# A change to a kernel

A Trainium2 kernel in raw Bass. Each change is traced through the code before it is run; then its result is given, and at the end why.

## The inputs

The reference program's inputs, by name, type and shape:

~~~text
x: float32 [4, 256, 256]
ctx_768: float32 [4, 4096, 192]
L0_xattn_Wq: float32 [256, 1024]
L0_xattn_Wk: float32 [192, 1024]
L0_xattn_Wv: float32 [192, 1024]
L0_xattn_Wo: float32 [1024, 256]
L0_xattn_bo: float32 [256]
L0_attn_q_w: float32 [256, 256]
L0_attn_k_w: float32 [256, 256]
L0_attn_v_w: float32 [256, 256]
L0_attn_Wq: float32 [16, 16, 16]
L0_attn_Wk: float32 [16, 16, 16]
L0_attn_g_w: float32 [256, 256]
L0_attn_g_b: float32 [256]
L0_attn_base_decay_logits: float32 [16, 16]
L0_attn_out_w: float32 [256, 256]
L0_attn_out_b: float32 [256]
L0_attn_ln_g: float32 [256]
L0_attn_ln_b: float32 [256]
L0_ffn_gate_w: float32 [8, 256]
L0_ffn_w1: float32 [8, 256, 256]
L0_ffn_b1: float32 [8, 256]
L0_ffn_w2: float32 [8, 256, 256]
L0_ffn_b2: float32 [8, 256]
L0_ffn_w3: float32 [8, 256, 256]
L0_ffn_b3: float32 [8, 256]
L0_ffn_sw1: float32 [512, 256]
L0_ffn_sw2: float32 [512, 256]
L0_ffn_sw3: float32 [256, 512]
~~~

## The kernel

This version passes the check below. Parts that the changes do not touch are left out, as marked.

~~~python
import concourse.bass as bass
from concourse import mybir
from contextlib import ExitStack
F32 = mybir.dt.float32
F32R = mybir.dt.float32r
ALU = mybir.AluOpType
ACT = mybir.ActivationFunctionType
AX = mybir.AxisListType
P = 128
DM = 256
ROWS = 256
RT = ROWS // P
KEYS = 4096
CTX = 192
HEADS = 16
DH = 64
CH = 512
NC = KEYS // CH
KT = CH // P
QH = 4
NG = HEADS // QH
EPS = 1e-5
MROW = 64
M2 = 96
def cross_attention(nc, nb, top, d):
    ctx = ExitStack()
    with ctx:
        def sb(name, shape, dt=F32):
            return ctx.enter_context(nc.sbuf_tensor(name, shape, dt))
        def sem(name):
            return ctx.enter_context(nc.semaphore(name))
        x1, ident, ones = top["x1"], top["ident"], top["ones"]
        NR = nb * RT
        C = sb("C", [P, 3, KEYS], F32R)
        craw = sb("craw", [P, 2, CH])
        KH = sb("KH", [P, 2, NC, CH], F32R)
        KL = sb("KL", [P, 2, NC, CH], F32R)
        V = sb("V", [P, NC * KT, QH * DH])
        PR = sb("PR", [P, 2, KT * ROWS])
        acc = sb("acc", [P, 2, KT * ROWS])
        wk = sb("wk", [P, 2, 4, P], F32R)
        wv = sb("wv", [P, 4, QH * DH], F32R)
        wq = sb("wq", [P, 2, 2, P])
        wo = sb("wo", [P, 2, 2, DM])
        Q1 = sb("Q1", [P, 2, 2, ROWS], F32R)
        Q2 = sb("Q2", [P, 2, 2, ROWS], F32R)
        qs = sb("qs", [P, ROWS])
        qh = sb("qh", [P, ROWS], F32R)
        amx = sb("amx", [P, 2, RT, NC])
        nmx = sb("nmx", [P, 2, RT])
        accf = sb("accf", [P, 2, ROWS])
        Ot = sb("Ot", [P, 2, ROWS])
        rl = sb("rl", [P, 2 * RT])
        zero = sb("zero", [P, 1])
        warm = sb("warm", [P, 1])
        xnT = sb("xnT_sb", [P, 2, ROWS])
        bo = sb("bo_sb", [P, DM])
        st6, mv, rs = sb("st6", [P, NR, 6]), sb("mv", [P, NR, 2]), sb("rs", [P, NR])
        flat = lambda t: t.rearrange("p a n -> p (a n)")
        xin = flat(PR[:, :, :]).rearrange("p (r n) -> p r n", n=DM)[:, 0:NR, :]
        raw = flat(V[:, :, :])
        rawk, rawv = raw[:, 0:2048], raw[:, 2048:4096]
# ... lines 63 to 75 stand in the diff
        wo_in = [sem(f"wo_in{i}") for i in range(2)]
        wv_in = sem("wv_in")
        k_ps, k_hi, k_lo = sem("k_ps"), sem("k_hi"), sem("k_lo")
        a_ps, a_max = sem("a_ps"), sem("a_max")
        s_ps, p_ready, pv_done = sem("s_ps"), sem("p_ready"), sem("pv_done")
        acc_done, fold_done = sem("acc_done"), sem("fold_done")
        o_sb = sem("o_sb")
        l_ps, rl_ready, out_ps, x_added = sem("l_ps"), sem("rl_ready"), sem("out_ps"), sem("x_added")
        q_ps, q_sb, q_hi, q_ready = sem("q_ps"), sem("q_sb"), sem("q_hi"), sem("q_ready")
        m_ready, m_ps, m_row = sem("m_ready"), sem("m_ps"), sem("m_row")
        v_ps, v_sb = sem("v_ps"), sem("v_sb")
        ln = norm_sems(sem, "n1")
        HS = 2 * 2 * NC
        V_JOB = {}
        for u in range(2 * NC):
            t = 18 + 9 * u // 5
            V_JOB[t % HS] = (u, t < HS)
        V_FIRST = sum(late for _, late in V_JOB.values())
        def loops(eng, quad):
            with eng.Fori(0, nb) as b:
                with eng.Fori(0, NG - 1) as g:
                    quad(b * NG + g, b, g, False)
                quad(b * NG + (NG - 1), b, NG - 1, True)
        block = ctx.enter_context(nc.Block())
        @block.sync
        def _(sp):
            def load_ctx(b, c, buf):
                sp.dma_start(crawb[buf], d["ctx"][bass.ds(b, 1), c].rearrange("o p t n -> p (o t) n")).then_inc(craw_in[buf], 16)
            def load_wk(p, slot):
                sp.dma_start(wk[:, slot, :, :].bitcast(F32), d["wk_split"][bass.ds(p, 1)].rearrange("o p t m -> p (o t) m")).then_inc(wk_in[slot], 16)
            def load_wq(p, slot):
                sp.dma_start(wq[:, slot, :, :], d["wq"][bass.ds(p, 1)].rearrange("o p t m -> p (o t) m")).then_inc(wq_in[slot], 16)
            def load_wo(p, slot):
                sp.dma_start(wo[:, slot, :, :], d["wo"][bass.ds(p, 1)].rearrange("o p h m -> p (o h) m")).then_inc(wo_in[slot], 16)
            def load_wv(g):
                sp.dma_start(wv[:].bitcast(F32), d["wv_split"][bass.ds(g, 1)].rearrange("o p t m -> p (o t) m")).then_inc(wv_in, 16)
# ... lines 112 to 146 stand in the diff
                    of_next = lambda k: (g * 2 + pi + k) % (HEADS // 2)
                    sp.wait_ge(k_ps, NC * p + NC)
                    load_wk(of_next(2), pi)
                    sp.wait_ge(q_ps, p + 1)
                    load_wq(of_next(2), pi)
                    if pi == 1:
                        sp.wait_ge(v_ps, it * 16 + 16)
                        load_wv((g + 1) % NG)
                    if last and pi == 0:
                        sp.wait_ge(q_ps, p + 2)
                        load_xnT((b + 1) % nb)
                        for c in range(NC):
                            sp.wait_ge(cready, b * NC + NC + c)
                            load_ctx((b + 1) % nb, c, 0)
                    sp.wait_ge(out_ps, 2 * p + 3)
                    load_wo(of_next(1), (pi + 1) % 2)
            loops(sp, quad)
        @block.tensor
        def _(pe):
            bank = lambda r: ps[:, r % 4, :]
            pe.wait_ge(c_in, 32)
            transpose_rows(pe, ln, NR, lambda r: x1[:, RT + r, :], bank, ident)
            pe.wait_ge(ln["t_sb"], NR)
            def split_product(out, stationary, moving):
                for i, (w, c) in enumerate([(0, 0), (0, 1), (2, 0), (1, 2), (3, 2)]):
                    mm = pe.matmul(out, stationary(w, c), moving(w, c), start=(i == 0), stop=(i == 4))
                return mm
            def project_q(slot):
                for t in range(2):
                    mm = pe.matmul(psM[:, 0:ROWS], wq[:, slot, t, :], xnT[:, t, :], start=(t == 0), stop=(t == 1))
                mm.then_inc(q_ps, 1)
            def project_k(slot, c):
                split_product(psK, lambda w, _: wk[:, slot, w, :], lambda _, k: C[:, k, c * CH:c * CH + CH]).then_inc(k_ps, 1)
            def guess(slot, h, c, before):
                for t in range(RT):
                    if before is not None:
                        pe.wait_ge(a_max, before + t - 1)
                    pe.matmul(psA[:, t, :], Q1[:, slot, h, t * P:t * P + P], KH[:, h, c, :],
                              start=True, stop=True).then_inc(a_ps, 1)
            def project_v(u):
                for k in range(2):
                    t = 2 * u + k
                    mm = split_product(psV[:, k * 256:k * 256 + 256], lambda _, c: C[:, c, t * P:t * P + P],
                                       lambda w, _: wv[:, w, :])
                mm.then_inc(v_ps, 1)
            def scores_part(part, slot, h, c, k, start=True):
                out = psS[:, k // 2, (k % 2) * ROWS:(k % 2) * ROWS + ROWS]
                if part == 0:
                    return pe.matmul(out, KH[:, h, c, k * P:k * P + P], Q1[:, slot, h, :], start=start, stop=False, skip_group_check=True)
                return pe.matmul(out, KL[0:M2, h, c, k * P:k * P + P], Q2[0:M2, slot, h, :], start=False, stop=True, skip_group_check=True)
            def scores(slot, h, c):
                for k in range(KT):
                    scores_part(0, slot, h, c, k)
                    mm = scores_part(1, slot, h, c, k)
                mm.then_inc(s_ps, 1)
            def scores_without_max(slot, h):
                for k in range(KT):
                    scores_part(0, slot, h, 0, k, start=(k % 2 == 0))
            def scores_with_max(slot, h):
                for k in range(KT):
                    mm = scores_part(1, slot, h, 0, k)
                mm.then_inc(s_ps, 1)
            def weighted_sum(hd, h, c):
                for k in range(KT):
                    half = k % 2
                    mm = pe.matmul(psO[half * DH:half * DH + DH, h * ROWS:h * ROWS + ROWS], V[:, c * KT + k, hd * DH:hd * DH + DH],
                                   PR[:, h, k * ROWS:k * ROWS + ROWS],
                                   start=(c == 0 and k < 2 and h == 0), stop=(c == NC - 1 and k >= 2), skip_group_check=True)
                mm.then_inc(pv_done, 1)
            def row_sums():
                for h in range(2):
                    for t in range(RT):
                        mm = pe.matmul(psM[:, 2 * h + t:2 * h + t + 1], accf[:, h, t * P:t * P + P], ones[:, 0:1], start=True, stop=True)
                mm.then_inc(l_ps, 1)
            def project_out(slot, h):
                for t in range(RT):
                    mm = pe.matmul(psM[:, t * DM:t * DM + DM], Ot[:, h, t * P:t * P + P], wo[:, slot, h, :], start=True, stop=True)
                mm.then_inc(out_ps, 1)
            def max_row(h):
                for t in range(RT):
                    mm = pe.matmul(psM[MROW:MROW + 1, ROWS + t * P:ROWS + t * P + P], nmx[:, h, t:t + 1], ident[:, :],
                                   start=True, stop=True)
                mm.then_inc(m_ps, 1)
            pe.wait_ge(xn_in, 16)
            pe.wait_ge(wq_in[0], 16)
            project_q(0)
            pe.wait_ge(wk_in[0], 16)
            for c in range(NC):
                pe.wait_ge(cready, c + 1)
                if c > 0:
                    pe.wait_ge(k_lo, 2 * c)
                    pe.wait_ge(k_hi, 4 * c)
                project_k(0, c)
                for u in range(2 * c, min(2 * c + 2, V_FIRST)):
                    if u == 0:
                        pe.wait_ge(wv_in, 16)
                        pe.wait_ge(wlo, 2)
                    else:
                        pe.wait_ge(v_sb, u)
                    project_v(u)
                if c > 0:
                    if c == 1:
                        pe.wait_ge(q_ready, 1)
# ... lines 250 to 256 stand in the diff
            for half in range(2):
                pe.matmul(psO[half * DH:half * DH + DH, :], V[:, 31, DH:2 * DH], PR[:, 1, 0:2 * ROWS],
                          start=True, stop=False, skip_group_check=True)
            def quad(it, b, g, last):
                for t in range(HS):
                    pi, c, h = t // (2 * NC), t % (2 * NC) // 2, t % 2
                    p, T = it * 2 + pi, it * HS + t
                    nslot = (pi + 1) % 2
                    chunk = NC * p + c
                    nchunk = chunk + NC
                    def sum_before():
                        pe.wait_ge(p_ready, T + 1)
                        u = (t - 1) % HS
                        if t > 0 and pi == 0:
                            pe.wait_ge(v_sb, it * 16 + 2 * (u % (2 * NC) // 2) + 2)
                        if t % (2 * NC) == 1:
                            pe.wait_ge(o_sb, p + 1)
                        weighted_sum(u // (2 * NC) * 2 + u % 2, u % 2, u % (2 * NC) // 2)
                    def next_keys():
                        if c == 0:
                            pe.wait_ge(wk_in[nslot], (it + 1 + pi) * 16)
                        if last and pi == 1:
                            pe.wait_ge(cready, b * NC + NC + c + 1)
                        pe.wait_ge(k_lo, 2 * nchunk)
                        project_k(nslot, c)
                    def next_guess(slot, k, n, c):
                        pe.wait_ge(k_hi, 4 * n + k + 3)
                        guess(slot, k, c, 4 * n + 2 * k)
                    def v_job():
                        u, ahead = V_JOB[t]
                        if u == 0:
                            pe.wait_ge(wv_in, (it + 1) * 16 + 16)
                        pe.wait_ge(v_sb, (it + ahead) * 16 + u)
                        project_v(u)
                    if c == 0 and h == 0:
                        pe.wait_ge(wq_in[nslot], (it + 1 + pi) * 16)
                        if last and pi == 1:
                            pe.wait_ge(xn_in, (b + 2) * 16)
                        pe.wait_ge(x_added, 4 * p + 4)
                        project_q(nslot)
                        next_guess(pi, 0, nchunk - 1, NC - 1)
                        sum_before()
                        next_guess(pi, 1, nchunk - 1, NC - 1)
                        pe.wait_ge(p_ready, T + 1)
                        scores_without_max(pi, 0)
                        pe.wait_ge(m_ready, 2 * p + 1)
                        pe.wait_ge(q_sb, p + 2)
                        max_row(0)
                        if t in V_JOB:
                            v_job()
                        pe.wait_ge(m_row, 2 * p + 1)
                        scores_with_max(pi, 0)
                    elif c == 0:
                        next_keys()
                        pe.wait_ge(m_ready, 2 * p + 2)
                        max_row(1)
                        pe.wait_ge(p_ready, T + 1)
                        scores_without_max(pi, 1)
                        pe.wait_ge(m_row, 2 * p + 2)
                        scores_with_max(pi, 1)
                        sum_before()
                    else:
                        pe.wait_ge(k_lo, 2 * chunk + h + 1)
                        pe.wait_ge(p_ready, T + 1)
                        scores(pi, h, c)
                        if h == 0:
                            if c == 1:
                                pe.wait_ge(q_ready, p + 2)
                            next_guess(nslot, 0, nchunk - 1, c - 1)
                            sum_before()
                            next_guess(nslot, 1, nchunk - 1, c - 1)
                        else:
                            next_keys()
                            sum_before()
                    if t in V_JOB and not (c == 0 and h == 0):
                        v_job()
                    if c == 2 and h == 0:
                        pe.wait_ge(fold_done, 4 * p + 4)
                        row_sums()
                    if c in (3, 4) and h == 0:
                        pe.wait_ge(rl_ready, p + 1)
                        pe.wait_ge(x_added, 4 * p + 2 * (c - 3) + 4)
                        pe.wait_ge(wo_in[nslot], (it + 1) * 16)
                        project_out(nslot, c - 3)
            loops(pe, quad)
            pairs = nb * HEADS // 2
            pe.wait_ge(p_ready, pairs * 2 * NC + 1)
            weighted_sum(QH - 1, 1, NC - 1)
            pe.wait_ge(fold_done, 4 * pairs + 4)
            pe.wait_ge(q_sb, pairs + 1)
            row_sums()
            pe.wait_ge(rl_ready, pairs + 1)
            pe.wait_ge(wo_in[1], (nb * NG + 1) * 16)
            pe.wait_ge(o_sb, pairs + 1)
            for h in range(2):
                pe.wait_ge(x_added, 4 * pairs + 2 * h + 4)
                project_out(1, h)
# ... lines 354 to 362 stand in the diff
            def keys_hi(c, h):
                own = slice(h * DH, h * DH + DH)
                act.activation(KH[own, h, c, :], psK[own], ACT.Copy).then_inc(k_hi, 1)
            def keys_hi_twice(c, before):
                for h in range(2):
                    own, other = slice(h * DH, h * DH + DH), slice((1 - h) * DH, (1 - h) * DH + DH)
                    act.wait_ge(k_hi, before + h + 1)
                    act.activation(KH[other, h, c, :], KH[own, h, c, :].bitcast(F32), ACT.Copy).then_inc(k_hi, 1)
            def scale_q():
# ... lines 372 to 394 stand in the diff
                    pi, c, h = t // (2 * NC), t % (2 * NC) // 2, t % 2
                    p, T = it * 2 + pi, it * HS + t
                    nchunk = NC * (p + 1) + c
                    if t == 0:
                        act.activation(warm[:], zero[:], ACT.Exp)
                    if c == 0 and h == 0:
                        act.wait_ge(q_ps, p + 2)
                        act.wait_ge(q_ready, p + 1)
                        scale_q()
                        act.wait_ge(m_ps, 2 * p + 2)
                        copy_max(pi, 0)
                        act.wait_ge(pv_done, T + 2)
                        act.wait_ge(out_ps, 2 * p + 1)
                        act.activation(flat(Ot[:, :, :]), psO, ACT.Copy).then_inc(o_sb, 1)
                    if c == 0 and h == 1:
                        act.wait_ge(k_ps, nchunk + 1)
                        keys_hi(c, 0)
                    act.wait_ge(s_ps, T + 1)
                    act.wait_ge(pv_done, T + 1)
                    act.wait_ge(acc_done, T + 1)
                    act.activation(PR[:, h, :], flat(psS), ACT.Exp).then_inc(p_ready, 1)
                    if c == 0 and h == 0:
                        act.wait_ge(m_ps, 2 * p + 3)
                        copy_max(pi, 1)
                    if h == 1:
                        if c > 0:
                            act.wait_ge(k_ps, nchunk + 1)
                            keys_hi(c, 0)
                        keys_hi(c, 1)
# ... lines 424 to 430 stand in the diff
            pairs = nb * HEADS // 2
            act.wait_ge(pv_done, pairs * 2 * NC + 2)
            act.wait_ge(out_ps, 2 * pairs + 1)
            act.activation(flat(Ot[:, :, :]), psO, ACT.Copy).then_inc(o_sb, 1)
        @block.vector
        def _(dve):
            def context_lo(c, buf):
                k = slice(c * CH, c * CH + CH)
                dve.tensor_tensor(C[:, 1, k], crawb[buf][:, 0, :], C[:, 0, k].bitcast(F32), ALU.subtract)
                dve.tensor_tensor(C[DH:, 2, k], crawb[buf][DH:, 1, :], C[DH:, 2, k].bitcast(F32), ALU.subtract).then_inc(cready, 1)
            def keys_lo(c, h):
                dve.tensor_tensor(KL[0:DH, h, c, :], psK[h * DH:h * DH + DH], KH[h * DH:h * DH + DH, h, c, :].bitcast(F32), ALU.subtract).then_inc(k_lo, 1)
            def chunk_max(h, c, t):
                dve.tensor_reduce(amx[:, h, t, c:c + 1], psA[:, t, :], AX.X, ALU.max).then_inc(a_max, 1)
            def negate_max(h):
                dve.tensor_reduce(nmx[:, h, :], amx[:, h, :, :], AX.X, ALU.max, negate=True).then_inc(m_ready, 1)
            def copy_v(u):
                dve.tensor_copy(flat(V[:, 2 * u:2 * u + 2, :]), psV).then_inc(v_sb, 1)
            def split_q(slot, before):
                dve.tensor_copy(qh[:], qs[:]).then_inc(q_hi, 1)
                dve.wait_ge(q_hi, before + 1)
                for h in range(2):
                    own = slice(h * DH, h * DH + DH)
                    dve.tensor_copy(Q1[0:DH, slot, h, :], qh[own, :].bitcast(F32))
# ... lines 455 to 491 stand in the diff
                for h in range(2):
                    if c > 0:
                        for t in range(RT):
                            dve.wait_ge(a_ps, 4 * (c - 1) + 2 * h + t + 1)
                            chunk_max(h, c - 1, t)
                    if c < NC - 1:
                        dve.wait_ge(k_hi, 4 * c + h + 1)
                        keys_lo(c, h)
            def quad(it, b, g, last):
                for t in range(HS):
                    pi, c, h = t // (2 * NC), t % (2 * NC) // 2, t % 2
                    p = it * 2 + pi
                    nchunk = NC * (p + 1) + c
                    if h == 0:
                        n = nchunk - 1
                        for k in range(2):
                            if c == 1:
                                dve.wait_ge(m_ready, 2 * p + 2)
                            for r in range(RT):
                                dve.wait_ge(a_ps, 4 * n + 2 * k + r + 1)
                                chunk_max(k, (c - 1) % NC, r)
                            if c == 0:
                                dve.wait_ge(a_max, 4 * n + 2 * k + 2)
                                dve.wait_ge(m_ps, 2 * p + 1)
                                negate_max(k)
                                if k == 0:
                                    for j in range(2):
                                        dve.wait_ge(k_hi, 4 * n + j + 1)
                                        keys_lo(NC - 1, j)
                    else:
                        if c == 0:
                            dve.wait_ge(q_sb, p + 2)
                            split_q((pi + 1) % 2, p + 1)
                        if c < NC - 1:
                            for j in range(2):
                                dve.wait_ge(k_hi, 4 * nchunk + j + 1)
                                keys_lo(c, j)
                    if t in V_JOB:
                        u, ahead = V_JOB[t]
                        dve.wait_ge(v_ps, (it + ahead) * 16 + u + 1)
                        copy_v(u)
                    if c == 2 and h == 0:
                        dve.wait_ge(l_ps, p + 1)
                        dve.wait_ge(x_added, 4 * p + 4)
                        dve.reciprocal(rl[:, :], psM[:, 0:2 * RT]).then_inc(rl_ready, 1)
                    if c in (3, 4) and h == 0:
                        k = c - 3
                        dve.wait_ge(rl_ready, p + 1)
                        dve.wait_ge(out_ps, 2 * p + k + 2)
                        dve.wait_ge(x_added, 4 * p + 2 * k + 4)
                        add_rows((p + NC - 1) // NC, k)
                    if last and 4 <= t < 4 + 2 * NC and h == 0:
                        k = (t - 4) // 2
                        dve.wait_ge(chi, b * NC + NC + k + 1)
                        context_lo(k, 0)
            def add_rows(slot, h):
                for t in range(RT):
# ... lines 549 to 554 stand in the diff
            dve.wait_ge(l_ps, pairs + 1)
            dve.wait_ge(x_added, 4 * pairs + 4)
            dve.reciprocal(rl[:, :], psM[:, 0:2 * RT]).then_inc(rl_ready, 1)
            dve.wait_ge(rl_ready, pairs + 1)
            for h in range(2):
                dve.wait_ge(out_ps, 2 * pairs + h + 2)
                dve.wait_ge(x_added, 4 * pairs + 2 * h + 4)
                add_rows(nb, h)
# ... lines 563 to 569 stand in the diff
                for t in range(HS):
                    pi, c, h = t // (2 * NC), t % (2 * NC) // 2, t % 2
                    p, T = it * 2 + pi, it * HS + t
                    pool.wait_ge(p_ready, T + 2)
                    if c == 0:
                        pool.wait_ge(fold_done, 4 * p + 2 * h + 2)
                        pool.tensor_tensor(acc[:, h, :], PR[:, h, :], zero[:, 0:1].to_broadcast([P, KT * ROWS]), ALU.add).then_inc(acc_done, 1)
                    else:
                        pool.wait_ge(acc_done, T + 1)
                        pool.tensor_tensor(acc[:, h, :], acc[:, h, :], PR[:, h, :], ALU.add).then_inc(acc_done, 1)
                    if c == NC - 1:
                        pool.wait_ge(acc_done, T + 3)
                        pool.tensor_tensor(acc[:, h, 0:512], acc[:, h, 0:512], acc[:, h, 512:1024], ALU.add).then_inc(fold_done, 1)
                        pool.wait_ge(fold_done, 4 * p + 2 * h + 5)
                        pool.wait_ge(l_ps, p + 1)
                        pool.tensor_tensor(accf[:, h, :], acc[:, h, 0:256], acc[:, h, 256:512], ALU.add).then_inc(fold_done, 1)
            loops(pool, quad)
def norm_sems(sem, name):
    return {k: sem(f"{name}_{k}") for k in ("stats", "mean", "var", "sqrt", "rstd", "normed", "t_ps", "t_sb")}
def norm_vector(dve, s, tiles, src, dst, st6, mv, rs, ready=None):
    for r in range(tiles):
        if ready:
            ready(r)
        dve.bn_stats(st6[:, r, :], src(r)).then_inc(s["stats"], 1)
    for r in range(tiles):
        dve.wait_ge(s["stats"], r + 1)
        dve.bn_aggr(mv[:, r, :], st6[:, r, :]).then_inc(s["mean"], 1)
    dve.wait_ge(s["mean"], tiles)
    dve.tensor_scalar(rs[:], mv[:, :, 1], EPS, None, ALU.add).then_inc(s["var"], 1)
    dve.wait_ge(s["sqrt"], 1)
    dve.reciprocal(rs[:], rs[:]).then_inc(s["rstd"], 1)
    dve.wait_ge(s["rstd"], 1)
    for r in range(tiles):
        dve.tensor_scalar(dst(r), src(r), mv[:, r, 0:1], rs[:, r:r + 1], ALU.subtract, ALU.mult).then_inc(s["normed"], 1)
def norm_sqrt(act, s, rs):
    act.wait_ge(s["var"], 1)
    act.activation(rs[:], rs[:], ACT.Sqrt).then_inc(s["sqrt"], 1)
def transpose_rows(pe, s, tiles, src, bank, ident):
    for r in range(tiles):
        pe.wait_ge(s["normed"], r + 1)
        if r >= 4:
            pe.wait_ge(s["t_sb"], r - 3)
        for t in range(2):
            mm = pe.transpose(bank(r)[:, t * P:t * P + P], src(r)[:, t * P:t * P + P], ident[:, :])
        mm.then_inc(s["t_ps"], 1)
def copy_rows(act, s, tiles, bank, dst):
    for r in range(tiles):
        act.wait_ge(s["t_ps"], r + 1)
        act.activation(dst[:, :, r * P:r * P + P], bank(r)[:, 0:2 * P].rearrange("p (t n) -> p t n", t=2), ACT.Copy).then_inc(s["t_sb"], 1)
def recurrence(nc, nb, top, d):
    x1, ident = top["x1"], top["ident"]
    NR = nb * RT
    N = nb * ROWS
    HALVES = max(1, N // 512)
    W = N // HALVES
    G = 2
    ctx = ExitStack()
    with ctx:
        def sb(name, shape, dt=F32):
            return ctx.enter_context(nc.sbuf_tensor(name, shape, dt))
        def sem(name):
            return ctx.enter_context(nc.semaphore(name))
        u = sb("u", [P, NR, DM])
        uT = sb("uT", [P, 2, N])
        w6 = sb("w6", [P, 6, 2, DM])
        bd = sb("bd", [P, 2, G, P])
        rope = sb("rope", [P, 2, W])
        gb = sb("gb", [P, G])
        dl = sb("dl", [P, G])
        dec = sb("dec", [P, G])
        seq = sb("seq", [P, N])
        dect = sb("dect", [P, G, N])
        selv = sb("selv", [P, 16, P])
        selvr = sb("selvr", [P, 16, P], F32R)
        sely = sb("sely", [P, 4, 32])
        ow = sb("ow", [P, G, DM])
        vecs = sb("vecs", [P, 3, DM])
        t1 = sb("t1", [P, 2, W])
        t2 = sb("t2", [P, 2, W])
        rot = sb("rot", [P, 2, W])
# ... lines 650 to 662 left out
        ln = norm_sems(sem, "n2")
# ... lines 664 to 688 left out
        def _(pe):
            transpose_rows(pe, ln, NR, lambda r: u[:, r, :], bank, ident)
            pe.wait_ge(ln["t_sb"], NR)
# ... lines 692 to 750 left out
        def _(act):
            norm_sqrt(act, ln, rs)
            copy_rows(act, ln, NR, bank, uT)
# ... lines 754 to 771 left out
        def _(dve):
            norm_vector(dve, ln, NR, lambda r: x1[:, RT + r, :], lambda r: u[:, r, :], st6, mv, rs)
# ... lines 774 to 812 left out
            dve.tensor_tensor(x1[:, RT:, :], u[:, :, :], x1[:, RT:, :], ALU.add).then_inc(fin, 1)
            dve.wait_ge(fin, 2)
        @block.gpsimd
        def _(pool):
# ... lines 817 to 829 left out
            pool.tensor_tensor(x1[:, RT:, :], x1[:, RT:, :], vecs[:, 2, :].unsqueeze(1).to_broadcast([P, NR, DM]), ALU.add).then_inc(fin, 1)
def experts(nc, nb, top, d, out):
    x2, ident = top["x1"], top["ident"]
    NR = nb * RT
    N = nb * ROWS
# ... lines 835 to 838 left out
    with ctx:
        def sb(name, shape, dt=F32):
            return ctx.enter_context(nc.sbuf_tensor(name, shape, dt))
        def sem(name):
            return ctx.enter_context(nc.semaphore(name))
# ... lines 844 to 849 left out
        be = sb("be", [P, 2, 3, 2])
# ... lines 851 to 872 left out
        ln = norm_sems(sem, "n4")
# ... lines 874 to 910 left out
        def _(pe):
            transpose_rows(pe, ln, NR, lambda r: w[:, r, :], bank, ident)
            pe.wait_ge(ln["t_sb"], NR)
# ... lines 914 to 931 left out
            for r in range(NR):
                if r >= 2:
                    pe.wait_ge(wm_sb, r - 1)
                pe.transpose(ps[0:2 * E, 6 + r % 2, 0:P], wm[:, r, :], ident[:, :]).then_inc(wm_ps, 1)
# ... lines 936 to 958 left out
            for r in range(NR):
# ... lines 960 to 963 left out
                for t in range(2):
                    mm = pe.transpose(ps[:, 4 + r % 4, t * P:t * P + P], yT[:, t, r * P:r * P + P], ident[:, :])
                mm.then_inc(f_ps, 1)
        @block.scalar
        def _(act):
            norm_sqrt(act, ln, rs)
            copy_rows(act, ln, NR, bank, wT)
# ... lines 971 to 994 left out
        def _(dve):
            norm_vector(dve, ln, NR, lambda r: x2[:, RT + r, :], lambda r: w[:, r, :], st6, mv, rs)
# ... lines 997 to 1057 left out
            for r in range(NR):
                dve.wait_ge(f_ps, r + 1)
                dve.tensor_tensor(w[:, r, :], ps[:, r % 4, 0:DM], x2[:, RT + r, :], ALU.add).then_inc(added, 1)
# ... lines 1061 to 1071 left out
def build(nc, nb, d, x1_out):
    top_ctx = ExitStack()
    with top_ctx:
        def sb(name, shape, dt=F32):
            return top_ctx.enter_context(nc.sbuf_tensor(name, shape, dt))
        x1 = sb("x1", [P, (nb + 1) * RT, DM])
        top = dict(x1=x1, ident=sb("ident_sb", [P, P]), ones=sb("ones_sb", [P, 1]))
        cross_attention(nc, nb, top, d)
        recurrence(nc, nb, top, d)
        experts(nc, nb, top, d, x1_out)
NB = 4
SCRATCH = {"xnT": (NB, P, 2, ROWS), "wk_split": (HEADS // 2, P, 4, P), "wv_split": (NG, P, 4, QH * DH), "wm_rows": (16, NB * ROWS)}
def layout(I, nb):
# ... lines 1085 to 1088 left out
    x, ctx = I["x"][:nb], I["ctx_768"][:nb]
    A["x"] = x.reshape(nb * RT, P, DM).transpose(1, 0, 2)
    t = ctx.transpose(0, 2, 1)
    c = np.stack([t[:, :P], np.concatenate([t[:, P:], t[:, P:]], 1)], 2)
    A["ctx"] = c.reshape(nb, P, 2, NC, CH).transpose(0, 3, 1, 2, 4)
    rows = lambda W: np.stack([W[:P], np.concatenate([W[P:], W[P:]], 0)], 1)
    A["wk"] = rows(I["L0_xattn_Wk"]).reshape(P, 2048)
    A["wv"] = rows(I["L0_xattn_Wv"]).reshape(P, 2048)
# ... lines 1097 to 1100 left out
    A["ident"] = np.eye(P, dtype=np.float32)
# ... lines 1102 to 1106 left out
    ang = np.arange(ROWS, dtype=f)[:, None] * inv[None, :]
# ... lines 1108 to 1118 left out
    A["seq"] = rep((np.arange(NB * ROWS) % ROWS != 0).astype(f), (P, NB * ROWS))
# ... lines 1120 to 1134 left out
def kernel(**inputs):
# ... lines 1136 to 1142 left out
    out = nc.dram_tensor("out_0", (P, NB * RT, DM), F32, kind="ExternalOutput").ap()
    build(nc, NB, d, out)
    r = run_bass_kernel_spmd(nc, [{"in_" + n: a for n, a in arrays.items()}], core_ids=[0])
    return np.ascontiguousarray(r.results[0]["out_0"].transpose(1, 0, 2).reshape(NB, ROWS, DM))
~~~

## The check

Each version is built for the chip and then run in the instruction-level simulator with its race detector on. The run must end, and the outputs must be finite and agree with the reference within bounds. A version can fail by a data race, a semaphore race, a deadlock, NaN or inf, wrong values, a read of memory that it has not written, or a refusal by the build. The simulator fills memory that was never written with NaN and refuses most reads of bytes that still belong to an earlier tile.

## Change 1, to the kernel above

~~~diff
--- before.py
+++ after.py
@@ -63,13 +63,15 @@
         xnT_all = raw[:, 6144:6144 + 2 * nb * ROWS].rearrange("p (t n) -> p t n", t=2)
         khf = KH[:, :, :, :].rearrange("p h c n -> p (h c n)")
         klf = KL[:, :, :, :].rearrange("p h c n -> p (h c n)")
-        crawb = [craw[:, :, :], acc[:, 0, :].rearrange("p (a n) -> p a n", a=2)]
+        crawb = [craw[:, :, :]] + [acc[:, h, :].rearrange("p (a n) -> p a n", a=2) for h in range(2)]
+        BUFS = len(crawb)
         ps = ctx.enter_context(nc.psum_tensor("ps1", [P, 8, 512], F32))
         psS, psK, psA, psO, psV, psM = ps[:, 0:2, :], ps[:, 2, :], ps[:, 3:5, :], ps[:, 5, :], ps[:, 6, :], ps[:, 7, :]
-        x_in, c_in, wraw_in = sem("x_in"), sem("c_in"), sem("wraw_in")
-        whi, wlo, wst, xst, xn_in = sem("whi"), sem("wlo"), sem("wst"), sem("xst"), sem("xn_in")
-        init = sem("init")
-        craw_in = [sem(f"craw_in{i}") for i in range(2)]
+        x_in, c_in = sem("x_in"), sem("c_in")
+        wkraw_in, wvraw_in, wk_st, wv_st = sem("wkraw_in"), sem("wvraw_in"), sem("wk_st"), sem("wv_st")
+        whi, wlo, xst, xn_in = sem("whi"), sem("wlo"), sem("xst"), sem("xn_in")
+        init, filled = sem("init"), sem("filled")
+        craw_in = [sem(f"craw_in{i}") for i in range(BUFS)]
         chi, cready = sem("chi"), sem("cready")
         wk_in = [sem(f"wk_in{i}") for i in range(2)]
         wq_in = [sem(f"wq_in{i}") for i in range(2)]
@@ -112,35 +114,38 @@
             def load_xnT(b):
                 sp.dma_start(xnT[:], d["xnT"][bass.ds(b, 1)].rearrange("o p t n -> p (o t) n")).then_inc(xn_in, 16)
             sp.dma_start(xin, d["x"]).then_inc(x_in, 16)
-            sp.dma_start(rawk, d["wk"]).then_inc(wraw_in, 16)
+            sp.dma_start(rawk, d["wk"]).then_inc(wkraw_in, 16)
             load_ctx(0, 0, 0)
+            sp.dma_start(ident[:], d["ident"]).then_inc(c_in, 16)
+            sp.dma_start(rawv, d["wv"]).then_inc(wvraw_in, 16)
             load_ctx(0, 1, 1)
-            sp.dma_start(ident[:], d["ident"]).then_inc(c_in, 16)
+            load_ctx(0, 2, 2)
             sp.dma_start(bo[:], d["bo"]).then_inc(c_in, 16)
             for p in range(2):
                 load_wq(p, p)
             kh = khf[:, 0:4096].bitcast(F32).rearrange("p (t h m) -> p t h m", t=4, h=HEADS // 2)
             kl = klf[:, 0:4096].bitcast(F32).rearrange("p (t g m) -> p t g m", t=4, g=NG)
             sp.wait_ge(wlo, 1)
+            for p in range(2):
+                sp.dma_start(wk[:, p, :, :].bitcast(F32), kh[:, :, p, :]).then_inc(wk_in[p], 16)
             for t in range(4):
-                sp.dma_start(d["wk_split"][:, :, t, :].rearrange("h p m -> p h m"), kh[:, t, :, :]).then_inc(wst, 16)
+                sp.dma_start(d["wk_split"][:, :, t, :].rearrange("h p m -> p h m"), kh[:, t, :, :]).then_inc(wk_st, 16)
+            sp.wait_ge(ln["t_sb"], NR)
+            sp.dma_start(xnT[:], xnT_all[:, :, 0:ROWS]).then_inc(xn_in, 16)
             sp.wait_ge(wlo, 2)
+            sp.dma_start(wv[:].bitcast(F32), kl[:, :, 0, :]).then_inc(wv_in, 16)
             for t in range(4):
-                sp.dma_start(d["wv_split"][:, :, t, :].rearrange("g p m -> p g m"), kl[:, t, :, :]).then_inc(wst, 16)
-            sp.wait_ge(wst, 128)
-            for p in range(2):
-                load_wk(p, p)
-            load_wv(0)
-            sp.wait_ge(ln["t_sb"], NR)
+                sp.dma_start(d["wv_split"][:, :, t, :].rearrange("g p m -> p g m"), kl[:, t, :, :]).then_inc(wv_st, 16)
             for b in range(nb):
                 sp.dma_start(d["xnT"][b], xnT_all[:, :, b * ROWS:b * ROWS + ROWS]).then_inc(xst, 16)
-            sp.wait_ge(xst, 16 * nb)
-            load_xnT(0)
             load_wo(NC - 1, 1)
             load_wo(0, 0)
-            for c in range(2, NC):
-                sp.wait_ge(cready, c - 1)
-                load_ctx(0, c, c % 2)
+            for c in range(BUFS, NC):
+                sp.wait_ge(cready, c - BUFS + 1)
+                load_ctx(0, c, c % BUFS)
+            sp.wait_ge(wk_st, 64)
+            sp.wait_ge(wv_st, 64)
+            sp.wait_ge(xst, 16 * nb)
             def quad(it, b, g, last):
                 for pi in range(2):
                     p = it * 2 + pi
@@ -250,7 +255,7 @@
                     for h in range(2):
                         pe.wait_ge(k_hi, 4 * (c - 1) + h + 3)
                         guess(0, h, c - 1, 4 * (c - 1) + 2 * h if 2 * (c - 1) + h > 0 else None)
-            pe.wait_ge(init, 5)
+            pe.wait_ge(filled, 6)
             pe.sem_inc(pv_done, 1)
             pe.sem_inc(out_ps, 1)
             pe.sem_inc(m_ps, 1)
@@ -354,9 +359,8 @@
         @block.scalar
         def _(act):
             norm_sqrt(act, ln, rs)
-            act.wait_ge(wraw_in, 16)
+            act.wait_ge(wkraw_in, 16)
             act.activation(khf[:, 0:2048], rawk, ACT.Copy).then_inc(whi, 1)
-            act.dma_start(rawv, d["wv"]).then_inc(wraw_in, 16)
             copy_rows(act, ln, NR, lambda r: ps[:, r % 4, :], xnT_all)
             def context_hi(c, buf):
                 act.activation(C[:, 0:3:2, c * CH:c * CH + CH], crawb[buf], ACT.Copy).then_inc(chi, 1)
@@ -372,23 +376,27 @@
                 act.activation(qs[:], psM[:, 0:ROWS], ACT.Copy, scale=float(DH) ** -0.5).then_inc(q_sb, 1)
             def copy_max(slot, h):
                 act.activation(Q2[MROW:MROW + 1, slot, h, :], psM[MROW:MROW + 1, ROWS:2 * ROWS], ACT.Copy).then_inc(m_row, 1)
-            for c in range(2):
-                act.wait_ge(craw_in[c], 16)
-                context_hi(c, c)
-            act.wait_ge(wraw_in, 32)
+            def first_context_hi(c):
+                act.wait_ge(craw_in[c % BUFS], 16 * (c // BUFS) + 16)
+                context_hi(c, c % BUFS)
+            first_context_hi(0)
+            act.wait_ge(wvraw_in, 16)
             act.activation(klf[:, 0:2048], rawv, ACT.Copy).then_inc(whi, 1)
+            for c in range(1, BUFS):
+                first_context_hi(c)
             act.wait_ge(q_ps, 1)
             scale_q()
-            act.wait_ge(wst, 128)
+            act.wait_ge(wk_st, 64)
+            act.wait_ge(wk_in[0], 16)
+            act.wait_ge(wk_in[1], 16)
             for c in range(NC):
-                if c + 2 < NC:
-                    act.wait_ge(craw_in[c % 2], 16 * ((c + 2) // 2) + 16)
-                    context_hi(c + 2, c % 2)
+                if c + BUFS < NC:
+                    first_context_hi(c + BUFS)
                 act.wait_ge(k_ps, c + 1)
                 keys_hi(c, 0)
                 keys_hi(c, 1)
                 keys_hi_twice(c, 4 * c)
-            act.wait_ge(init, 5)
+            act.wait_ge(filled, 6)
             act.sem_inc(p_ready, 1)
             def quad(it, b, g, last):
                 for t in range(HS):
@@ -424,7 +432,7 @@
                         keys_hi_twice(c, 4 * nchunk)
                     if last and 4 <= t < 4 + 2 * NC and h == 0:
                         k = (t - 4) // 2
-                        act.wait_ge(craw_in[0], 64 + (b * NC + k + 1) * 16)
+                        act.wait_ge(craw_in[0], 16 * -(-NC // BUFS) + (b * NC + k + 1) * 16)
                         act.wait_ge(k_ps, NC * (it * 2 + 1) + k + 1)
                         context_hi(k, 0)
             loops(act, quad)
@@ -455,37 +463,28 @@
                     dve.tensor_copy(Q2[0:DH, slot, h, :], qh[own, :].bitcast(F32))
                     ins = dve.tensor_tensor(Q1[DH:, slot, h, :], qs[own, :], qh[own, :].bitcast(F32), ALU.subtract)
                 ins.then_inc(q_ready, 1)
-            dve.memset(ones[:], 1.0)
-            dve.memset(zero[:], 0.0)
-            dve.memset(accf[:, :, :], 1.0)
-            dve.memset(Q2[MROW:M2].bitcast(F32), 0.0).then_inc(init, 1)
             dve.wait_ge(x_in, 16)
             norm_vector(dve, ln, NR, lambda r: xin[:, r, :], lambda r: x1[:, RT + r, :], st6, mv, rs)
             dve.wait_ge(whi, 1)
             dve.tensor_tensor(khf[:, 2048:4096], rawk, khf[:, 0:2048].bitcast(F32), ALU.subtract).then_inc(wlo, 1)
-            for c in range(2):
+            def first_context_lo(c):
                 dve.wait_ge(chi, c + 1)
-                context_lo(c, c)
+                context_lo(c, c % BUFS)
+            first_context_lo(0)
             dve.wait_ge(whi, 2)
             dve.tensor_tensor(klf[:, 2048:4096], rawv, klf[:, 0:2048].bitcast(F32), ALU.subtract).then_inc(wlo, 1)
+            for c in range(1, BUFS):
+                first_context_lo(c)
+            dve.wait_ge(q_sb, 1)
+            split_q(0, 0)
             dve.wait_ge(ln["t_ps"], NR)
             dve.wait_ge(c_in, 32)
             dve.tensor_tensor(x1[:, RT:, :], xin, bo[:, :].unsqueeze(1).to_broadcast([P, NR, DM]), ALU.add).then_inc(init, 1)
-            dve.memset(x1[:, 0:RT, :], 0.0)
-            dve.wait_ge(init, 2)
-            dve.memset(PR[:, 1, :], 0.0).then_inc(init, 1)
-            dve.wait_ge(q_sb, 1)
-            split_q(0, 0)
-            dve.wait_ge(wst, 128)
-            dve.memset(KL[MROW:M2].bitcast(F32), 0.0).then_inc(init, 1)
-            dve.wait_ge(init, 4)
-            dve.memset(KL[MROW:MROW + 1].bitcast(F32), 1.0)
-            dve.wait_ge(xst, 16 * nb)
-            dve.memset(V[:, 28:32, :], 0.0).then_inc(init, 1)
+            dve.wait_ge(wv_st, 64)
+            dve.wait_ge(wv_in, 16)
             for c in range(NC):
-                if c + 2 < NC:
-                    dve.wait_ge(chi, c + 3)
-                    context_lo(c + 2, c % 2)
+                if c + BUFS < NC:
+                    first_context_lo(c + BUFS)
                 for u in range(2 * c, min(2 * c + 2, V_FIRST)):
                     dve.wait_ge(v_ps, u + 1)
                     copy_v(u)
@@ -549,6 +548,7 @@
                     row = x1[:, bass.ds(slot * RT + t, 1), :].rearrange("p o n -> p (o n)")
                     dve.scalar_tensor_tensor(out=row, in0=psM[:, t * DM:t * DM + DM], scalar=rl[:, 2 * h + t:2 * h + t + 1], in1=row,
                                              op0=ALU.mult, op1=ALU.add).then_inc(x_added, 1)
+            dve.wait_ge(filled, 6)
             dve.sem_inc(x_added, 4)
             loops(dve, quad)
             pairs = nb * HEADS // 2
@@ -563,7 +563,26 @@
             dve.wait_ge(x_added, 4 * pairs + 8)
         @block.gpsimd
         def _(pool):
-            pool.wait_ge(init, 5)
+            pool.memset(ones[:], 1.0)
+            pool.memset(zero[:], 0.0)
+            pool.memset(accf[:, :, :], 1.0)
+            pool.memset(x1[:, 0:RT, :], 0.0).then_inc(filled, 1)
+            pool.wait_ge(filled, 1)
+            pool.memset(Q2[MROW:M2].bitcast(F32), 0.0).then_inc(filled, 1)
+            pool.wait_ge(filled, 2)
+            pool.wait_ge(wv_st, 64)
+            pool.wait_ge(wv_in, 16)
+            pool.memset(KL[MROW:M2].bitcast(F32), 0.0).then_inc(filled, 1)
+            pool.wait_ge(filled, 3)
+            pool.memset(KL[MROW:MROW + 1].bitcast(F32), 1.0).then_inc(filled, 1)
+            pool.wait_ge(filled, 4)
+            pool.wait_ge(init, 1)
+            pool.memset(PR[:, 1, :], 0.0).then_inc(filled, 1)
+            pool.wait_ge(xst, 16 * nb)
+            pool.wait_ge(xn_in, 16)
+            pool.memset(V[:, 28:32, :], 0.0).then_inc(filled, 1)
+            pool.wait_ge(cready, NC)
+            pool.wait_ge(filled, 6)
             pool.sem_inc(acc_done, 2)
             pool.sem_inc(fold_done, 4)
             def quad(it, b, g, last):
~~~

### Trace

1. The diff in order.
   - Buffers: `crawb` gains a third entry, `acc[:, 1, :]`; `BUFS` = 3. `wraw_in` splits into `wkraw_in`/`wvraw_in`, `wst` into `wk_st`/`wv_st`; `filled` is new.
   - sync: `wv` is loaded by SP; context chunk 2 loads early; `wk`, `wv` and `xnT` are filled from SBUF rather than from DRAM; the store waits move to the end of the prologue.
   - tensor: `init` 5 becomes `filled` 6.
   - scalar: new order of `context_hi` and weight halves; waits `wk_st` 64 and `wk_in[0]`, `wk_in[1]`.
   - vector: memsets leave; `split_q(0, 0)` moves earlier; waits `wv_st`, `wv_in`; `filled` 6 before `x_added`.
   - gpsimd: takes the memsets.

2. Semaphore totals. `craw_in[0]` in the prologue receives chunks 0, 3, 6, which is 48; with NC = 8, `-(-8 // 3)` = 3 and 16*3 = 48. The quad wait for k = 0, b = 0 is 64, the fourth load. Buffers 1 and 2 get chunks 1, 4, 7 and 2, 5. `first_context_hi(7)` waits `craw_in[1]` at 16*2+16 = 48, the third load there. These counts agree.

3. Context ring. SP loads chunk 3 after `cready` 1, chunk 7 after `cready` 5 (chunk 4 done, buffer 1). `cready` comes from `context_lo`, which follows `chi`, so both readers are done. Within `context_lo` only the second DVE op increments; the queue is in order, and an earlier read finishes first as in-order execution. Closed by `sp.wait_ge(cready, c - BUFS + 1)`.

4. Does `acc[:, 1, :]` collide with Pool's accumulation? The first Pool `acc` write is in `quad`, after `pool.wait_ge(cready, NC)`, that is 8, hence all chunks consumed. `acc[:, 0]` is covered by the same line.

5. `wk` from SBUF: `kh` is `khf[:, 0:4096]` viewed as (t h m), t = 4, h = 8, m = 128. Positions 0:2048 hold hi for t = 0, 1, and 2048:4096 lo for t = 2, 3. `kh[:, :, p, :]` is [P, 4, 128], matching `wk[:, p]`. The DRAM route wrote `wk_split[h, p, t, m]` from `kh[:, t, h, m]`, so the values agree. `wlo` 1 covers the lo write, which waited on `whi` 1, so both halves are finished. For `wv`, `kl[:, :, 0, :]` with m = 256 gives [P, 4, 256], equal to `wv`; `wlo` 2 closes it, as DVE increments the two in order.

6. Who overwrites KH while those DMAs read? ACT `keys_hi` writes KH only after `wk_st` 64 and both `wk_in` at 16. All four stores and both copies are then complete; later `wk_in` increments need `k_ps` at 8 and more. KH offset 0:4096 is h = 0, all chunks, and ACT is the sole KH writer. PE reads it after `k_hi`.

7. KL: DVE's `keys_lo` writes after `wv_st` 64 and `wv_in` 16. Pool memsets `KL[64:96]` after the same waits. Do the two overlap? `keys_lo` writes partitions 0 to 63 only, so no. Can `wv_in` reach 16 with a different load? The next is `load_wv` in the quad, after `v_ps` 16. No ambiguity. PE reads `KL[0:M2]` only in the quads, after `filled` 6. The second KL memset waits `filled` 3, ordering it after the first.

8. `rawk`, `rawv`, `xnT_all` all lie in V (8192 floats per partition: 32*256). `rawk` 0:2048, `rawv` 2048:4096, `xnT_all` 6144:8192 with nb = 4. `copy_v(u)` writes V chunks 2u, 2u+1, or floats 512u onward. How far does the prologue go? V_JOB has t = 18 + 9u//5: u = 0..7 give 18..30, u = 8 gives 32. So V_FIRST counts `t < HS`, which holds for u = 0..7, namely 8, floats 0:4096. Readers of `rawk` are ACT's Copy and DVE's subtract; those of `rawv` likewise, all finished by `wlo` 2. V floats 4096 upward are written in the quads, from u = 8. Job u = 8 at t = 32 % 32 = 0 writes 4096:4608; u = 15 at t = 45 % 32 = 13 reaches 8192. These must follow `xst` and the `xnT` copy: the quad on DVE starts after `filled` 6.

9. Pool memsets V[28:32], floats 7168:8192, after `xst` 64 and `xn_in` 16. `xn_in` 16 marks the SP copy from `xnT_all[:, :, 0:ROWS]`, so the readers of `xnT_all` have finished. Then `filled` 6 gates PE's dummy matmul on `V[:, 31]` and `PR[:, 1, 0:512]`. SP issues the `xnT` copy after `ln["t_sb"]` = NR = 8, so ACT's rows have landed.

10. PR: `xin` occupies 8*256 = 2048 floats, all of PR. Its readers are `norm_vector` and the DVE x1 addition, which increments `init`. Pool waits `init` 1, the sole `init` increment, then memsets. PE transposes x1, not `xin`. The x1 addition overwrites rows that PE transposes; DVE waits `ln["t_ps"]` 8 first. Closed.

11. Removed DVE memsets against their readers. `zero` is read by ACT `warm` (t = 0) and Pool; ACT waits `filled` 6. `ones` is read in `row_sums`, after that gate. `accf` is read by PE then too. Do the first three Pool memsets, which have no increment, complete before `filled` 1 fires? Each core processes in order over the same partitions, and later increments follow; the instruction-completion semaphore of the fourth comes after them. Q2's memset covers 64 to 95, while `split_q` writes Q2 0 to 63, disjoint; ACT's `copy_max` on row 64 follows `filled` 6. x1 rows 0:2 are read by `add_rows` in the quad, past DVE's `filled` 6.

12. Is `ident` ready? PE waits `c_in` 32, both loads, before transposing. DVE's `c_in` 32 covers `bo`.

13. Deadlock on the moved `split_q`: DVE reaches `q_sb` 1 after `first_context_lo(1)`, `(2)`. `q_sb` comes from ACT `scale_q`, after `q_ps` 1 from PE `project_q(0)`, needing `xn_in` 16 and `wq_in[0]`. `xn_in` needs SP past `ln["t_sb"]` 8, from ACT's `copy_rows`, which precedes. `t_sb` needs PE's transposes, needing `normed`. SP's `wlo` 1 needs `whi` 1, needing `wkraw_in`. No cycle appears. ACT between holds `first_context_hi(0..2)`, whose loads SP issues at the start, and `wvraw_in`, also issued there.

14. DVE then waits `wv_st` 64; SP issues those after `wlo` 2, already posted. ACT's `context_hi(3)` needs `cready` 1. PE `project_k(0, 0)` needs `cready` 1; u = 0 needs `wv_in` and `wlo` 2. Trip c = 0: ACT processes chunk 3, DVE `first_context_lo(3)`, then `copy_v(0)`, `copy_v(1)`, then keys. PE c = 1 waits `k_lo` 2, `k_hi` 4. Last useful trip c = 4 loads chunk 7. Advances without a cycle. SP's late waits for `load_ctx` precede only final store waits in the prologue.

15. psM bank: `project_q(0)` writes it, ACT reads it. The transposes use banks 0 to 3, and psK is bank 2, psA 3 to 4. `project_k` writes bank 2 after PE's `ln["t_sb"]` 8. Closed.

16. DRAM reloads: `load_wk` in the quads reads `wk_split` after SP's `wk_st` 64; `wv_split` after `wv_st` 64; `xnT` after `xst` 64. `load_wk(of_next(2), pi)` overwrites `wk` slots after `k_ps`. PE's first read of slot 1 waits `wk_in[1]` at (it+1+pi)*16 = 16, the SBUF copy. All counts stay unchanged from one increment per slot.

17. Pool's `acc_done` and `fold_done` seeds follow `filled` 6 and `cready` 8; ACT's Exp waits `acc_done`. `x_added` 4 is now after `filled` 6, and DVE reaches it having finished the prologue; Pool's path needs `init` 1 only, posted earlier. Does Pool's `cready` 8 stay an unambiguous wait? The next `cready` increments occur in the last quad, behind Pool's `acc_done`.

18. One remaining question: x1 rows 0:2 and `accf` could alias older tiles. They are distinct `sb` allocations, and this is the first phase. The SBUF-side DMA patterns keep partitions in dim 0, as the Trainium skill's DMA page asks.

19. The riskiest new access is the third context buffer in `acc[:, 1, :]`, closed by `pool.wait_ge(cready, NC)`; next is the SBUF copy of `wk`, closed by ACT's `wk_in` waits. No fault stands; the forecast is a pass.

Verdict before the run: it passes the check (chance of passing: 82 in 100).

### Result

The version passed the check.

## Why change 1 passed

A near version failed with a semaphore race:

~~~text
SemaphoreRace: Activation (I-3660) waits for semaphore $102 wraw_in >= 16, which can be met by SP (I-53) (incremented it to 16) and also by SP (I-56) (incremented it to 32): on hardware the wait may pass after either.
~~~

From that version to this one (the hunks that bear on the fault; 3 others are left out):

~~~diff
--- before.py
+++ after.py
@@ -68,6 +68,7 @@
         ps = ctx.enter_context(nc.psum_tensor("ps1", [P, 8, 512], F32))
         psS, psK, psA, psO, psV, psM = ps[:, 0:2, :], ps[:, 2, :], ps[:, 3:5, :], ps[:, 5, :], ps[:, 6, :], ps[:, 7, :]
-        x_in, c_in, wraw_in = sem("x_in"), sem("c_in"), sem("wraw_in")
-        whi, wlo, wst, xst, xn_in = sem("whi"), sem("wlo"), sem("wst"), sem("xst"), sem("xn_in")
+        x_in, c_in = sem("x_in"), sem("c_in")
+        wkraw_in, wvraw_in, wk_st, wv_st = sem("wkraw_in"), sem("wvraw_in"), sem("wk_st"), sem("wv_st")
+        whi, wlo, xst, xn_in = sem("whi"), sem("wlo"), sem("xst"), sem("xn_in")
         init, filled = sem("init"), sem("filled")
         craw_in = [sem(f"craw_in{i}") for i in range(BUFS)]
@@ -114,8 +115,8 @@
                 sp.dma_start(xnT[:], d["xnT"][bass.ds(b, 1)].rearrange("o p t n -> p (o t) n")).then_inc(xn_in, 16)
             sp.dma_start(xin, d["x"]).then_inc(x_in, 16)
-            sp.dma_start(rawk, d["wk"]).then_inc(wraw_in, 16)
+            sp.dma_start(rawk, d["wk"]).then_inc(wkraw_in, 16)
             load_ctx(0, 0, 0)
             sp.dma_start(ident[:], d["ident"]).then_inc(c_in, 16)
-            sp.dma_start(rawv, d["wv"]).then_inc(wraw_in, 16)
+            sp.dma_start(rawv, d["wv"]).then_inc(wvraw_in, 16)
             load_ctx(0, 1, 1)
             load_ctx(0, 2, 2)
@@ -129,5 +130,5 @@
                 sp.dma_start(wk[:, p, :, :].bitcast(F32), kh[:, :, p, :]).then_inc(wk_in[p], 16)
             for t in range(4):
-                sp.dma_start(d["wk_split"][:, :, t, :].rearrange("h p m -> p h m"), kh[:, t, :, :]).then_inc(wst, 16)
+                sp.dma_start(d["wk_split"][:, :, t, :].rearrange("h p m -> p h m"), kh[:, t, :, :]).then_inc(wk_st, 16)
             sp.wait_ge(ln["t_sb"], NR)
             sp.dma_start(xnT[:], xnT_all[:, :, 0:ROWS]).then_inc(xn_in, 16)
@@ -135,5 +136,5 @@
             sp.dma_start(wv[:].bitcast(F32), kl[:, :, 0, :]).then_inc(wv_in, 16)
             for t in range(4):
-                sp.dma_start(d["wv_split"][:, :, t, :].rearrange("g p m -> p g m"), kl[:, t, :, :]).then_inc(wst, 16)
+                sp.dma_start(d["wv_split"][:, :, t, :].rearrange("g p m -> p g m"), kl[:, t, :, :]).then_inc(wv_st, 16)
             for b in range(nb):
                 sp.dma_start(d["xnT"][b], xnT_all[:, :, b * ROWS:b * ROWS + ROWS]).then_inc(xst, 16)
@@ -358,5 +360,5 @@
         def _(act):
             norm_sqrt(act, ln, rs)
-            act.wait_ge(wraw_in, 16)
+            act.wait_ge(wkraw_in, 16)
             act.activation(khf[:, 0:2048], rawk, ACT.Copy).then_inc(whi, 1)
             copy_rows(act, ln, NR, lambda r: ps[:, r % 4, :], xnT_all)
@@ -379,5 +381,5 @@
                 context_hi(c, c % BUFS)
             first_context_hi(0)
-            act.wait_ge(wraw_in, 32)
+            act.wait_ge(wvraw_in, 16)
             act.activation(klf[:, 0:2048], rawv, ACT.Copy).then_inc(whi, 1)
             for c in range(1, BUFS):
@@ -385,5 +387,5 @@
             act.wait_ge(q_ps, 1)
             scale_q()
-            act.wait_ge(wst, 64)
+            act.wait_ge(wk_st, 64)
             act.wait_ge(wk_in[0], 16)
             act.wait_ge(wk_in[1], 16)
~~~

The easiest place to break was the `rawv` load. In the passing kernel ACT issued it, after its own `act.wait_ge(wraw_in, 16)`, so only the `rawk` load could meet that wait. The change moves it to SP, behind `rawk` with no wait between them.

The near version kept one `wraw_in`. Its message says `wraw_in >= 16` can be met by SP I-53, which took it to 16, or by I-56, which took it to 32. These are the `rawk` and `rawv` loads, the only two SP loads that increment `wraw_in` in the printed diff. The ACT wait guards the Copy of `rawk` into `khf`, so the other load's increment could release it early.

The rule behind the message, for DMAs in flight on one semaphore: an increment that a wait does not count must be ordered after the wait or after the increments that it counts. The Trainium skill's DMA page agrees: completion is not FIFO per issuing engine, and two DMAs in flight sharing a semaphore can pass a wait early.

Here `then_inc(wkraw_in, 16)` and `then_inc(wvraw_in, 16)` give each load its own semaphore, and each wait of 16 needs that whole load.

The near version's `act.wait_ge(wst, 64)` also waited for a partial count: eight stores of 16 shared `wst`, and SP issued the `wv` stores without waiting for the `wk` stores. The message does not name it; not run alone. `wk_st` totals 4 × 16 = 64, so its wait needs all four stores.

On a chip. No chip run of this version is shown, and a pass in the simulator leaves that open.

The trace in hindsight. The decisive point was not tested: step 1 lists the split of `wraw_in` and `wst`, but no step asks which increments could meet the waits on `wkraw_in`, `wvraw_in` and `wk_st`. Steps 6, 7, 10 and 17 ask it of `wk_in`, `wv_in`, `init` and `cready`; steps 6, 7 and 16 rely on the full totals `wk_st` 64 and `wv_st` 64.

Step 6 is false in "ACT is the sole KH writer". DVE also writes KH, through `khf[:, 2048:4096]`; that write is ordered before the copies and stores by `wlo` 1. Step 17 is false in "Pool's path needs `init` 1 only": before `filled` 6 Pool also waits `wv_st` 64, `wv_in` 16, `xst` 64 and `xn_in` 16.

Step 19 ranks the third context buffer riskiest; the near version's run shows the shared load semaphore did break. The other recounted numbers hold: 48 for `craw_in[0]`, `V_FIRST` 8, `NR` 8, `xst` 64. The pass settles the deadlock doubts of steps 13 and 14 in the simulator only.

To carry over. When a DMA moves from an engine that issued it after a wait to a queue that issues it with no wait behind another DMA on the same semaphore, check whether a partial-count wait can now be met by either, and whether each load has its own semaphore.
